# A change to a kernel

A Trainium2 kernel in Tile for eight cores. Each change is traced through the code before it is run; then its result is given, and at the end why.

## The inputs

From the reference program:

~~~python
kernel_name = 'mk_seq_postln_d1_jaxref_r4_a7640d'
_drawn_inputs = setup_float32
def setup_float32(seed: int=0):
    np.random.seed(seed)
    _w = jnp.asarray
    def _L0_attn_setup():
        import jax, jax.numpy as jnp
        import numpy as np
        B, S, D, H = (2, 512, 512, 16)
        HD = D // H
        key = jax.random.key(0)
        kx, kq, kk, kv, ko = jax.random.split(key, 5)
        scale = 1.0 / np.sqrt(D)
        return {'x': jax.random.normal(kx, (B, S, D), dtype=jnp.float32), 'wq': jax.random.normal(kq, (D, D), dtype=jnp.float32) * scale, 'wk': jax.random.normal(kk, (D, D), dtype=jnp.float32) * scale, 'wv': jax.random.normal(kv, (D, D), dtype=jnp.float32) * scale, 'wo': jax.random.normal(ko, (D, D), dtype=jnp.float32) * scale}
    _L0_attn_in = _L0_attn_setup()
    def _L0_ffn_setup():
        import jax, jax.numpy as jnp
        import numpy as np
        RANK = 64
        SCALING = 1.0 / RANK
        TEMPERATURE = 1.0
        key = jax.random.key(0)
        k_x, k_a, k_b, k_w = jax.random.split(key, 4)
        B_, S, D = (4, 512, 512)
        E, R, O = (8, RANK, 512)
        x = jax.random.normal(k_x, (B_, S, D), dtype=jnp.float32)
        A = jax.random.normal(k_a, (E, R, D), dtype=jnp.float32) * (1.0 / np.sqrt(D))
        Bw = jax.random.normal(k_b, (E, O, R), dtype=jnp.float32) * 0.02
        Wr = jax.random.normal(k_w, (E, D), dtype=jnp.float32) * (1.0 / np.sqrt(D))
        br = jnp.zeros((E,), dtype=jnp.float32)
        return {'x': x, 'A': A, 'B': Bw, 'Wr': Wr, 'br': br}
    _L0_ffn_in = _L0_ffn_setup()
    _d = {'L0_attn_x': _L0_attn_in['x'], 'L0_attn_wq': _L0_attn_in['wq'], 'L0_attn_wk': _L0_attn_in['wk'], 'L0_attn_wv': _L0_attn_in['wv'], 'L0_attn_wo': _L0_attn_in['wo'], 'L0_ffn_A': _L0_ffn_in['A'], 'L0_ffn_B': _L0_ffn_in['B'], 'L0_ffn_Wr': _L0_ffn_in['Wr'], 'L0_ffn_br': _L0_ffn_in['br']}
    _x0 = _d['L0_attn_x']
    _d['L0_attn_x'] = jax.random.normal(jax.random.fold_in(jax.random.key(0), 1), (4, 1024, 512), dtype=_x0.dtype)
    del _x0
    return _d
def setup_float32(seed=0):
    import zlib
    import numpy as np
    out = dict(_drawn_inputs(seed))
    spreads = {'L0_ffn_br': (0.0, 0.8)}
    factors = {'L0_ffn_A': 8.0, 'L0_ffn_B': 8.0, 'L0_ffn_Wr': 8.0}
    for name, (base, spread) in spreads.items():
        noise = np.random.default_rng([zlib.crc32(name.encode()), seed]).standard_normal(out[name].shape)
        drawn = base * np.exp(spread * noise) if base else spread * noise
        out[name] = jnp.asarray(drawn.astype(out[name].dtype))
    for name, factor in factors.items():
        out[name] = (out[name] * factor).astype(out[name].dtype)
    return out
def setup_inputs():
    return {k: jnp.asarray(v).astype(jnp.bfloat16) for k, v in setup_float32(0).items()}
~~~

## The kernel

This version passes the check below.

~~~python
import concourse.bass as bass
import concourse.tile as tile
from concourse import mybir
from concourse.masks import make_identity
from concourse.replica_groups import get_cc_xor_peer_info
BF = mybir.dt.bfloat16
F32 = mybir.dt.float32
U32 = mybir.dt.uint32
ACT = mybir.ActivationFunctionType
OP = mybir.AluOpType
GROUP = [list(range(8))]
NQT = 4
SHIFT = 56.0
Z_MIN, Z_MAX = 1e-25, 1e36
ARMS = 128
PBUFS = 28
PRIO_PV = (40, 40, 42, 30)
PRIO_POST = (41, 41.5, 43)
LAT = 0.19
def input_shard_spec():
    return {
        "L0_attn_wo": ("hbm", ("core_a", "core_b")),
        "L0_ffn_A": ("hbm", None, ("core_a", "core_b")),
        "L0_ffn_B": (("core_a", "core_b"), "hbm", None),
    }
def kernel(tc, ins, outs):
    from contextlib import ExitStack
    with ExitStack() as ctx:
        Kernel(tc, ins, outs, ctx).run()
class Op:
    def __init__(self, eng, dur, fn, deps, prio, pool, n, rel):
        self.eng, self.dur, self.fn, self.prio = eng, dur, fn, prio
        self.deps = [(d, LAT) if isinstance(d, Op) else d for d in deps if d is not None]
        self.pool, self.n, self.rel = pool, n, rel
        self.end = None
class Plan:
    def __init__(self):
        self.ops, self.seq = [], 0
    def op(self, eng, dur, fn, deps=(), prio=100, pool=None, n=1, rel=()):
        o = Op(eng, dur, fn, deps, prio, pool, n, rel)
        o.idx = len(self.ops)
        self.ops.append(o)
        return o
    def run(self, bufs, scores, exps, idle, start=0.0):
        free = {}
        allocs = {p: [] for p in bufs}
        todo = list(self.ops)
        is_score = {o: k for k, o in enumerate(scores)}
        nxt = 0
        while todo:
            best, ready = None, []
            while nxt < len(scores) and scores[nxt].end is not None:
                nxt += 1
            for o in todo:
                t = max(free.get(o.eng, start), start)
                ok = True
                for d, lat in o.deps:
                    if d.end is None:
                        ok = False
                        break
                    t = max(t, d.end + (lat if d.eng != o.eng else 0.0 if o.eng == "P" else 0.1))
                if not ok:
                    continue
                if o.pool:
                    al, nb = allocs[o.pool], bufs[o.pool]
                    for j in range(o.n):
                        i = len(al) + j - nb
                        if i >= 0:
                            r = al[i]
                            if r is None or r.end is None:
                                ok = False
                                break
                            t = max(t, r.end + LAT)
                    if not ok:
                        continue
                if o.eng == "P" and o not in is_score and 1 <= nxt < len(scores):
                    k = nxt
                    e0 = exps[k - 1][0]
                    if e0.end is not None:
                        due = e0.end
                    else:
                        pend = [e for q in exps[:k] for e in q if e.end is None]
                        due = free.get("A", start) + 0.91 * (pend.index(e0) + 1)
                        if scores[k - 1].end is not None:
                            due = max(due, scores[k - 1].end + 0.91)
                    if all(d.end is not None for d, _ in scores[k].deps if d is not e0 and d.eng != "A"):
                        if t + o.dur > due + 0.22 and t >= due - 0.9:
                            t = max(t, due + 0.01) + 0.35
                key = (t, o.prio, o.idx)
                if nxt >= len(scores):
                    ready.append((t, o))
                if best is None or key < best[0]:
                    best = (key, o)
            assert best is not None, "nothing can run"
            (t, _, _), o = best
            if nxt >= len(scores) and o.eng in "PV" and o.prio > 20:
                for t2, c in ready:
                    if c.eng == o.eng and c.prio <= 20 and t2 < t + o.dur - 0.05 and (best[0][2] == o.idx or t2 < t):
                        t, o = t2, c
                        break
            if o.eng == "P":
                gap = t - free.get("P", start)
                if nxt >= len(scores):
                    idle(int((gap - 0.1) / 0.33), True)
                elif nxt > 0 and gap > 0.3:
                    al, nb = allocs["m"], bufs["m"]
                    if all(r is not None and r.end is not None and r.end + LAT < t - gap for r in al[-nb:]):
                        idle(int((gap - 0.1) / 0.14), False)
            o.start, o.end = t, t + o.dur
            free[o.eng] = o.end
            if o.pool:
                al = allocs[o.pool]
                for j in range(o.n):
                    al.append(o.rel_ops[j])
            todo.remove(o)
            o.fn()
        return max(o.end for o in self.ops)
class Kernel:
    def __init__(self, tc, ins, outs, ctx):
        self.tc, self.nc, self.ins, self.out = tc, tc.nc, ins, outs[0]
        self.per = ctx.enter_context(tc.sbuf_pool(name="per", bufs=1))
        self.wk = ctx.enter_context(tc.sbuf_pool(name="wk", bufs=2))
        self.pp = ctx.enter_context(tc.sbuf_pool(name="pp", bufs=PBUFS))
        self.ps = ctx.enter_context(tc.psum_pool(name="ps", bufs=3))
        self.pm = ctx.enter_context(tc.psum_pool(name="pm", bufs=2))
        self.plan = Plan()
        self.t = {}
    def load(self):
        nc, per, ins = self.nc, self.per, self.ins
        x = ins["L0_attn_x"]
        w = {n: ins["L0_attn_" + n][:, :].rearrange("(t p) d -> p t d", p=128) for n in ("wq", "wk", "wv")}
        self.xs = per.tile([128, 4, 512], BF, name="xs")
        self.wraw = {n: per.tile([128, 2, 512], BF, name="raw" + n) for n in ("wq", "wk")}
        self.rraw = per.tile([128, 4, 128], BF, name="rraw")
        E = mybir.EngineType
        for arm in self.tc.SwitchCoreId([E.SP, E.Activation], n=ARMS):
            b, h = arm.logical % 8 // 2, arm.logical % 2
            xv = x[b, h * 512 : h * 512 + 512, :].rearrange("(t p) d -> p t d", p=128)
            j, ic = arm.logical % 2, arm.logical % 8 // 2
            cols = slice(ic * 128, ic * 128 + 128)
            nc.sync.dma_start(out=self.xs[:, 0, :], in_=xv[:, 0, :])
            nc.scalar.dma_start(out=self.xs[:, 1, :], in_=xv[:, 1, :])
            nc.sync.dma_start(out=self.wraw["wk"][:, 0, :], in_=w["wk"][:, 0, :])
            nc.scalar.dma_start(out=self.wraw["wq"][:, 0, :], in_=w["wq"][:, 0, :])
            nc.sync.dma_start(out=self.xs[:, 2:4, :], in_=xv[:, 2:4, :])
            for n in ("wk", "wq"):
                nc.sync.dma_start(out=self.wraw[n][:, 1, :], in_=w[n][:, 1, :])
            nc.sync.dma_start(out=self.rraw[:, 0:2, :], in_=w["wv"][:, 2 * j : 2 * j + 2, cols])
            for m, n in ((2, "wk"), (3, "wq")):
                nc.sync.dma_start(out=self.rraw[:, m, :], in_=w[n][:, 2 + j, cols])
        self.zero = per.tile([128, 512], BF, name="zero")
        nc.vector.memset(self.zero[:], 0.0)
        self.ident = per.tile([128, 128], BF, name="ident")
        make_identity(nc, self.ident[:])
        self.lraw = per.tile([128, 3, 2, 128], BF, name="lraw")
        nc.sync.dma_start(out=self.lraw[:, 0], in_=ins["L0_attn_wo"][:, :].rearrange("(t p) j -> p t j", p=128))
        nc.sync.dma_start(out=self.lraw[:, 1], in_=ins["L0_ffn_A"][:, :, :].rearrange("e r d -> (e r) d").rearrange("(t p) j -> p t j", p=128))
        for e in range(2):
            nc.sync.dma_start(out=self.lraw[:, 2, :, e * 64 : e * 64 + 64], in_=ins["L0_ffn_B"][e, :, :].rearrange("(t p) r -> p t r", p=128))
        self.wrs = per.tile([8, 512], BF, name="wrs")
        nc.sync.dma_start(out=self.wrs[:], in_=ins["L0_ffn_Wr"][:, :])
        self.brow = per.tile([1, 8], BF, name="brow")
        nc.sync.dma_start(out=self.brow[:], in_=ins["L0_ffn_br"][:].rearrange("(a e) -> a e", a=1))
        self.br = per.tile([128, 8], BF, name="br")
        nc.sync.dma_start(out=self.br[:], in_=ins["L0_ffn_br"][:].partition_broadcast(128))
        self.xT = [per.tile([128, 4, 256], BF, name=f"xT{i}") for i in range(2)]
        self.wT = {n: [per.tile([128, 4, 128], BF, name=f"{n}T{g}") for g in range(2)] for n in ("wq", "wk")}
        self.rmine = per.tile([128, 4, 128], BF, name="rmine")
        self.rall8 = per.tile([128, 8, 4, 128], BF, name="rall8")
        self.qT = [[per.tile([128, 256], BF, name=f"qT{g}{i}") for i in range(2)] for g in range(4)]
        self.kT = [[per.tile([128, 512], BF, name=f"kT{i}{g}") for g in range(4)] for i in range(2)]
        self.vA = [[per.tile([128, 2, 16, 33], BF, name=f"vA{i}{c}") for c in range(2)] for i in range(2)]
        for c in range(2):
            nc.gpsimd.memset(self.vA[0][c][:, :, :, 32:33], 1.0)
        self.lmine = per.tile([128, 3, 256], BF, name="lmine")
        self.lall = per.tile([128, 8, 3, 256], BF, name="lall")
        self.ones = per.tile([1, 128], BF, name="ones")
        nc.gpsimd.memset(self.ones[:], 1.0)
        self.WrT = per.tile([128, 4, 8], BF, name="WrT")
        self.iota = per.tile([128, 8], F32, name="iota")
        nc.gpsimd.iota(self.iota[:], pattern=[[1, 8]], base=0, channel_multiplier=0, allow_small_or_imprecise_dtypes=True)
        self.mhalf = per.tile([128, 1], F32, name="mhalf")
        nc.gpsimd.memset(self.mhalf[:], -0.5)
        self.rall = per.tile([128, NQT, 16, 1], F32, name="rall")
        self.flag = per.tile([128, 5], F32, name="flag")
        self.flags = per.tile([128, 8], F32, name="flags")
        nc.gpsimd.memset(self.flags[:], 0.0)
        self.flagb = per.tile([128, 2], BF, name="flagb")
        nc.gpsimd.memset(self.flagb[:], 1.0)
        self.flagi = per.tile([1, 1], mybir.dt.int32, name="flagi")
        self.ao = [per.tile([128, 16, 32], BF, name=f"ao{i}") for i in range(NQT)]
        self.ga = [per.tile([128, 8, 512], BF, name=f"ga{i}") for i in range(NQT)]
    def op(self, *a, **kw):
        return self.plan.op(*a, **kw)
    def psum(self, pool, shape, dt):
        if pool == "m":
            return self.pm.tile(shape, dt, name="m", tag="m")
        return self.ps.tile(shape, dt, name="s", tag="s", offset=0)
    def through_psum(self, pe, shape, dt, cost, evacs, deps, prio, pool="m", parts=1):
        box = []
        def fill(i):
            if i == 0:
                box.append(self.psum(pool, shape, dt))
            pe(*box, *([i] if parts > 1 else []))
        p = first = self.op("P", cost / parts, lambda: fill(0), deps, prio, pool)
        for i in range(1, parts):
            p = self.op("P", cost / parts, (lambda i=i: fill(i)), [p], prio - 0.5)
        outs = [self.op(e, c, (lambda f=f: f(box[0])), [p], prio) for e, c, f in evacs]
        first.rel_ops = [outs[-1]]
        return outs
    def copy(self, eng, out, in_):
        if eng == "A":
            self.nc.scalar.copy(out, in_)
        else:
            self.nc.vector.tensor_copy(out, in_)
    def transposes(self, blocks, evacs, deps, prio, pool="m"):
        n = len(blocks)
        def pe(t):
            for j, b in enumerate(blocks):
                self.nc.tensor.transpose(t[:, j, :], b(), self.ident[:])
        return self.through_psum(pe, [128, n, 128], BF, 0.068 * n, evacs, deps, prio, pool)
    def tx(self, tt, deps, prio, pool="m", eng="V"):
        blocks = [(lambda dc=dc: self.xs[:, tt, dc * 128 : dc * 128 + 128]) for dc in range(4)]
        f = lambda t: self.copy(eng, self.xT[tt // 2][:, :, tt % 2 * 128 : tt % 2 * 128 + 128], t[:])
        return self.transposes(blocks, [(eng, 0.33 if eng == "V" else 0.48, f)], deps, prio, pool)
    def tw(self, n, j, deps, prio, pool="m", eng="V"):
        blocks = [(lambda ic=ic: self.wraw[n][:, j, ic * 128 : ic * 128 + 128]) for ic in range(4)]
        f = lambda t: self.copy(eng, self.wT[n][j][:], t[:])
        return self.transposes(blocks, [(eng, 0.33 if eng == "V" else 0.48, f)], deps, prio, pool)
    def weight(self, n, g, ic):
        if g < 2:
            return self.wT[n][g][:, ic, :]
        return self.rall8[:, 2 * ic + g - 2, 2 if n == "wk" else 3, :]
    def wv(self, ic):
        return self.rall8[:, 2 * ic : 2 * ic + 2, 0:2, :]
    def share(self, mine, every, sem, deps):
        def send():
            cc = self.cc
            inc = cc.remote_dma_broadcast_einops(every, mine, remote_sem=cc.sems[sem], local_sem=cc.sems[14], repeat="R p f -> S p R f")
            cc.wait_inc(cc.sems[sem], inc, acquire=[every])
        return self.op("G", 0.1, send, deps, 1)
    def rest_t(self, deps, prio):
        blocks = [(lambda j=j: self.rraw[:, j, :]) for j in range(4)]
        done = self.transposes(blocks, [("V", 0.33, lambda t: self.copy("V", self.rmine[:], t[:]))], deps, prio)
        return (self.share(self.rmine[:].rearrange("p m f -> p (m f)"), self.rall8[:].rearrange("p r m f -> p r (m f)"), 12, done), 5.0)
    def proj(self, n, g, i, deps, prio, pool="m", eng="V"):
        dst = self.qT[g][i][:] if n == "wq" else self.kT[0][g][:, 256 * i : 256 * i + 256]
        def pe(t, part):
            for ic in (2 * part, 2 * part + 1):
                self.nc.tensor.matmul(t[:], lhsT=self.weight(n, g, ic), rhs=self.xT[i][:, ic, :], start=(ic == 0), stop=(ic == 3))
        f = lambda t: self.copy(eng, dst, t[:])
        return self.through_psum(pe, [128, 256], F32, 0.52, [(eng, 0.33, f)], deps, prio, pool, 2)
    def vproj(self, c, deps, prio):
        def pe(t, part):
            for ic in (part,):
                self.nc.tensor.matmul(
                    t[:],
                    lhsT=self.xT[c // 2][:, ic, c % 2 * 128 : c % 2 * 128 + 128],
                    rhs=self.wv(ic),
                    start=(ic == 0),
                    stop=(ic == 3),
                )
        f = lambda t: self.copy("V", self.vA[0][c // 2][:, c % 2, :, 0:32], t[:].rearrange("p (h d) -> p h d", d=32))
        return self.through_psum(pe, [128, 512], F32, 1.06, [("V", 0.6, f)], deps, prio, parts=4)
    def exchange(self, src, dst, sem, deps):
        def send():
            for arm in self.tc.SwitchCoreId([mybir.EngineType.Pool], n=ARMS):
                to = get_cc_xor_peer_info(arm.logical, 1, node_id_4=arm.node_id_4)
                self.cc.remote_dma(
                    dst, src, remote_sem=self.cc.sems[sem], local_sem=self.cc.sems[13], pid=to.peer_pid, routing_id=to.peer_routing_id, dma_engine_mask=to.peer_dma_mask
                )
        def wait():
            for arm in self.tc.SwitchCoreId([mybir.EngineType.Pool], n=ARMS):
                to = get_cc_xor_peer_info(arm.logical, 1, node_id_4=arm.node_id_4)
                self.cc.wait_inc(self.cc.sems[sem], bin(to.peer_dma_mask).count("1"), acquire=[dst])
        return (self.op("G", 0.1, lambda: (send(), wait()), deps, 1), 2.6)
    def late_t(self, deps, prio):
        blocks = [(lambda m=m, t=t: self.lraw[:, m, t, :]) for m in range(3) for t in range(2)]
        def f(t):
            tv = t[:].rearrange("p (m t) o -> p m (t o)", m=3)
            self.copy("V", self.lmine[:, 0:2, :], tv[:, 0:2, :])
            self.nc.vector.tensor_scalar(out=self.lmine[:, 2, :], in0=tv[:, 2, :], scalar1=1.0 / 64.0, scalar2=None, op0=OP.mult)
        done = self.transposes(blocks, [("V", 0.6, f)], deps, prio)[-1]
        return [(self.share(self.lmine[:].rearrange("p m f -> p (m f)"), self.lall[:].rearrange("p r m f -> p r (m f)"), 4, [done]), 7.5)]
    def late(self, m, j):
        return self.lall[:, 2 * j : 2 * j + 2, m, :]
    def wr_t(self, deps, prio):
        def pe(t):
            for dc in range(4):
                self.nc.tensor.transpose(t[:, dc, :], self.wrs[:, dc * 128 : dc * 128 + 128], self.ident[0:8, 0:8])
        return self.through_psum(pe, [128, 4, 8], BF, 0.15, [("V", 0.1, lambda t: self.copy("V", self.WrT[:], t[:]))], deps, prio)
    def warm(self, n):
        t = self.psum("s", [128, 512], F32)
        for _ in range(n):
            self.nc.tensor.matmul(t[:], lhsT=self.zero[:, 0:128], rhs=self.zero[:], start=True, stop=True)
    def scores(self, q):
        qts, g, src, cs = q
        nq = 128 * len(qts)
        s = self.s[q] = [self.psum("s", [128, 2, len(cs), nq], F32) for _ in range(2)]
        q0 = 128 * (qts[0] % 2)
        for ci, c in enumerate(cs):
            for h in range(4):
                self.nc.tensor.matmul(
                    s[h // 2][:, h % 2, ci, :],
                    lhsT=self.kT[src][g][32 * h : 32 * h + 32, c * 128 : c * 128 + 128],
                    rhs=self.qT[g][qts[0] // 2][32 * h : 32 * h + 32, q0 : q0 + nq],
                    start=True,
                    stop=True,
                )
    def exp(self, q, u):
        qts, g, src, cs = q
        p = self.pp.tile([128, 2, len(cs), 128 * len(qts)], BF, name="p", tag="p")
        self.nc.scalar.activation(p[:], self.s[q][u][:], ACT.Exp, bias=-SHIFT)
        for ci, c in enumerate(cs):
            for j, qt in enumerate(qts):
                for h in range(2):
                    self.P[qt, g, src, c, 2 * u + h] = p[:, h, ci, j * 128 : j * 128 + 128]
    def pv_pe(self, t, qt, g, srcs, heads=range(4)):
        for h in heads:
            for src in srcs:
                for c in range(4):
                    self.nc.tensor.matmul(
                        t[:, h, :],
                        lhsT=self.P[qt, g, src, c, h],
                        rhs=self.vA[src][c // 2][:, c % 2, g * 4 + h, :],
                        start=(src == 0 and c == 0 and h == 0),
                        stop=(src == 1 and c == 3 and h == 3),
                        skip_group_check=True,
                    )
    def pv_norm(self, t, qt, g, h0=0, h1=4):
        nc = self.nc
        z = self.w([128, 4, 1], F32, "z")
        a, b = g * 4 + h0, g * 4 + h1
        r = self.rall[:, qt, a:b, :]
        nc.vector.tensor_scalar(out=z[:, h0:h1], in0=t[:, h0:h1, 32:33], scalar1=1e-30, scalar2=None, op0=OP.max)
        nc.vector.reciprocal(r, z[:, h0:h1])
        nc.vector.tensor_tensor(out=self.ao[qt][:, a:b, :], in0=t[:, h0:h1, 0:32], in1=r.to_broadcast([128, h1 - h0, 32]), op=OP.mult)
    def pv(self, qt, g, deps, prio):
        return self.through_psum(
            lambda t, part: self.pv_pe(t, qt, g, (0, 1), (part,)),
            [128, 4, 33],
            F32,
            0.85,
            [("V", 0.5, lambda t: self.pv_norm(t, qt, g))],
            deps,
            prio,
            parts=4,
        )[0]
    def pv_last(self, qt, g, own, sib, prio):
        box = []
        def first(h):
            if h == 0:
                box.append(self.psum("m", [128, 4, 33], F32))
            self.pv_pe(box[0], qt, g, (0,), [h])
        p0 = pa = self.op("P", 0.12, lambda: first(0), own, 39, "m")
        for h in range(1, 4):
            p0 = self.op("P", 0.12, (lambda h=h: first(h)), [p0], 39)
        p1 = self.op("P", 0.22, lambda: self.pv_pe(box[0], qt, g, (1,), (0, 1)), [p0, sib[0]], prio)
        p2 = self.op("P", 0.22, lambda: self.pv_pe(box[0], qt, g, (1,), (2, 3)), [p1, sib[1]], prio)
        b = self.op("V", 0.45, lambda: self.pv_norm(box[0], qt, g), [p2], prio)
        pa.rel_ops = [b]
        return b
    def all_sent(self):
        cc = self.cc
        cc.wait_inc(
            cc.sems[14],
            2 * self.nc.gpsimd.remote_dma_broadcast_local_sem_inc,
            acquire_for_writing=[self.lmine[:], self.rmine[:]],
            block_collective=True,
        )
        src = [t[:] for t in self.kT[0] + self.vA[0]]
        for arm in self.tc.SwitchCoreId([mybir.EngineType.Pool], n=ARMS):
            to = get_cc_xor_peer_info(arm.logical, 1, node_id_4=arm.node_id_4)
            cc.wait_inc(cc.sems[13], len(src) * bin(to.peer_dma_mask).count("1"), acquire_for_writing=src, block_collective=True)
    def unsafe(self):
        nc, f = self.nc, self.flag
        r = self.rall[:].rearrange("p a b c -> p (a b c)")
        nc.vector.tensor_reduce(out=f[:, 0:1], in_=r, axis=mybir.AxisListType.X, op=OP.max)
        nc.vector.tensor_reduce(out=f[:, 1:2], in_=r, axis=mybir.AxisListType.X, op=OP.min)
        nc.vector.tensor_scalar(out=f[:, 2:3], in0=f[:, 0:1], scalar1=1.0 / Z_MIN, scalar2=None, op0=OP.is_gt)
        nc.vector.tensor_scalar(out=f[:, 3:4], in0=f[:, 1:2], scalar1=1.0 / Z_MAX, scalar2=f[:, 2:3], op0=OP.is_lt, op1=OP.add)
    def send_flags(self):
        cc, sem, nc = self.cc, self.cc.sems[5], self.nc
        for arm in self.tc.SwitchCoreId([mybir.EngineType.Pool], n=ARMS):
            r = arm.logical % 8
            if r:
                to = get_cc_xor_peer_info(arm.logical, r, node_id_4=arm.node_id_4)
                cc.remote_dma(
                    self.flags[:, r : r + 1], self.flag[:, 3:4], remote_sem=sem, pid=to.peer_pid, routing_id=to.peer_routing_id, dma_engine_mask=to.peer_dma_mask
                )
            else:
                nc.gpsimd.tensor_copy(self.flags[:, 0:1], self.flag[:, 3:4])
                cc.wait_inc(sem, self.from_all(arm), acquire=[self.flags[:]])
    def from_all(self, arm):
        masks = [get_cc_xor_peer_info(arm.logical ^ q, q, node_id_4=arm.node_id_4).peer_dma_mask for q in range(1, 8)]
        return sum(bin(m).count("1") for m in masks)
    def any_flag(self):
        nc = self.nc
        nc.vector.tensor_reduce(out=self.flag[:, 4:5], in_=self.flags[:], axis=mybir.AxisListType.X, op=OP.max)
        nc.vector.tensor_copy(self.flagb[:, 0:1], self.flag[:, 4:5])
        t = self.bank(1)
        nc.tensor.matmul(t[0:1, 0:1], lhsT=self.flagb[:, 0:1], rhs=self.flagb[:, 1:2], start=True, stop=True)
        nc.vector.tensor_copy(self.flagi[:], t[0:1, 0:1])
    def gather(self, qb, o):
        ga, cc, sem, nc = self.ga[qb], self.cc, self.cc.sems[qb], self.nc
        ov = self.out[:, :, :].rearrange("a (h t p) d -> t p a h d", p=128, h=2)
        E = mybir.EngineType
        engines = [E.Pool, E.SP] + ([E.Activation] if qb == NQT - 1 else [])
        for arm in self.tc.SwitchCoreId(engines, n=ARMS):
            r = arm.logical % 8
            if r:
                to = get_cc_xor_peer_info(arm.logical, r, node_id_4=arm.node_id_4)
                cc.remote_dma(
                    ga[:, r, :], o[:], remote_sem=sem, pid=to.peer_pid, routing_id=to.peer_routing_id, dma_engine_mask=to.peer_dma_mask
                )
            else:
                nc.sync.dma_start(out=ov[qb, :, 0, 0], in_=o[:])
                inc = self.from_all(arm)
                cc.wait_inc(sem, inc, acquire=[ga[:]])
                q2 = nc.scalar if qb == NQT - 1 else nc.sync
                q2.dma_start(out=ov[qb, :, 0, 1], in_=ga[:, 1, :])
                nc.sync.dma_start(out=ov[qb, :, 1], in_=ga[:, 2:4, :])
                q2.dma_start(out=ov[qb, :, 2], in_=ga[:, 4:6, :])
                nc.sync.dma_start(out=ov[qb, :, 3], in_=ga[:, 6:8, :])
    def w(self, shape, dt, name):
        return self.wk.tile(shape, dt, name=name, tag=name)
    def norm(self, d, y, o, deps, prio, eng="G"):
        nc = self.nc
        st = lambda: d[y + "st"]
        def stats():
            d[y + "st"] = self.w([128, 6], F32, "st")
            d[y + "mv"] = self.w([128, 2], F32, "mv")
            d[y + "rs"] = self.w([128, 2], F32, "rs")
            nc.vector.bn_stats(d[y + "st"][:], d[y][:])
            nc.vector.bn_aggr(d[y + "mv"][:], d[y + "st"][:])
        def rstd():
            rs = d[y + "rs"]
            nc.gpsimd.tensor_scalar(out=rs[:, 0:1], in0=d[y + "mv"][:, 1:2], scalar1=1e-5, scalar2=None, op0=OP.add)
            nc.gpsimd.tensor_tensor(out=rs[:, 1:2], in0=rs[:, 0:1], in1=self.mhalf[:], op=OP.pow)
        def fin():
            d[o] = self.w([128, 512], BF, o)
            (nc.gpsimd if eng == "G" else nc.vector).tensor_scalar(
                out=d[o][:], in0=d[y][:], scalar1=d[y + "mv"][:, 0:1], scalar2=d[y + "rs"][:, 1:2], op0=OP.subtract, op1=OP.mult
            )
        a = self.op("V", 0.85, stats, deps, prio)
        b = self.op("G", 0.8, rstd, [a], prio)
        return self.op(eng, 2.1 if eng == "G" else 0.46, fin, [b], prio)
    def mm4(self, t, lhs, m, start=True, js=range(4), stop=True):
        for j in js:
            rhs = self.WrT[:, j, :] if m is None else self.late(m, j)
            self.nc.tensor.matmul(t[:, :], lhsT=lhs[:, j, :], rhs=rhs, start=(start and j == js[0]), stop=(stop and j == 3))
    def flip(self, d, src, dst, deps, prio):
        def f(t):
            d[dst] = self.w([128, 4, 128], BF, dst)
            self.copy("V", d[dst][:], t[:])
        blocks = [(lambda j=j: d[src][:, j * 128 : j * 128 + 128]) for j in range(4)]
        return self.transposes(blocks, [("V", 0.34, f)], deps, prio)[-1]
    def turn(self, d, qt, js, deps, prio, eng="V"):
        def f(t):
            if js[0] == 0:
                d["aT"] = self.w([128, 4, 128], BF, "aT")
            self.copy(eng, d["aT"][:, js[0] : js[-1] + 1, :], t[:])
        blocks = [(lambda j=j: self.ao[qt][:, 4 * j : 4 * j + 4, :].rearrange("p h d -> p (h d)")) for j in js]
        return self.transposes(blocks, [(eng, 0.08 + 0.065 * len(js), f)], deps, prio)[-1]
    def router_steps(self, d, with_bias):
        nc = self.nc
        def rt1():
            if with_bias:
                d["l"] = self.w([128, 8], F32, "l")[:]
            for n, dt, c in (("mx", F32, 8), ("ix", U32, 8), ("ixf", F32, 1), ("nm", F32, 1), ("e", F32, 8), ("se", F32, 2)):
                d[n] = self.w([128, c], dt, n)
            d["oh"] = self.w([128, 8, 1], F32, "oh")
            if with_bias:
                nc.vector.tensor_tensor(out=d["l"], in0=d["lp"][:], in1=self.br[:], op=OP.add)
            else:
                d["l"] = d["lp0"][:, 0:8]
        def rt2():
            nc.vector.max(d["mx"][:], d["l"])
            nc.vector.tensor_scalar(out=d["nm"][:], in0=d["mx"][:, 0:1], scalar1=-1.0, scalar2=None, op0=OP.mult)
        def rt3():
            nc.vector.max_index(d["ix"][:], d["mx"][:], d["l"])
            nc.vector.tensor_copy(d["ixf"][:], d["ix"][:, 0:1])
        def rte():
            nc.scalar.activation(d["e"][:], d["l"], ACT.Exp, bias=d["nm"][:], accum_out=d["se"][:, 0:1])
        def rt4():
            nc.vector.reciprocal(d["se"][:, 1:2], d["se"][:, 0:1])
            nc.vector.tensor_scalar(
                out=d["oh"][:, :, 0], in0=self.iota[:], scalar1=d["ixf"][:], scalar2=d["se"][:, 1:2], op0=OP.is_equal, op1=OP.mult
            )
        return rt1, rt2, rte, rt3, rt4
    def router(self, d, lg, prio, with_bias):
        rt1, rt2, rte, rt3, rt4 = self.router_steps(d, with_bias)
        l = self.op("V", 0.1 if with_bias else 0.01, rt1, [lg], prio)
        m = self.op("V", 0.3, rt2, [l], prio)
        e = self.op("A", 0.3, rte, [m], -20)
        i = self.op("V", 0.2, rt3, [m], prio)
        oh = self.op("V", 0.3, rt4, [e, i], prio)
        return (l if with_bias else i), e, oh
    def mask(self, d, t, e0, e1):
        if e0 == 0:
            d["hm"] = self.w([128, 512], BF, "hm")
        self.nc.vector.tensor_tensor(
            out=d["hm"][:, e0 * 64 : e1 * 64].rearrange("p (e r) -> p e r", r=64),
            in0=t[:, e0 * 64 : e1 * 64].rearrange("p (e r) -> p e r", r=64),
            in1=d["oh"][:, e0:e1, :].to_broadcast([128, e1 - e0, 64]),
            op=OP.mult,
        )
    def post_body(self, qb, pvs, late, wr, prio):
        nc = self.nc
        d = {}
        at = self.turn(d, qb, range(4), pvs, prio)
        def add1(t):
            d["y"] = self.w([128, 512], F32, "y")
            nc.vector.tensor_tensor(out=d["y"][:], in0=t[:], in1=self.xs[:, qb, :], op=OP.add)
        mm = lambda lhs, m: lambda t, part: self.mm4(t[:], d[lhs], m, start=not part, js=(part,), stop=True)
        y = self.through_psum(mm("aT", 0), [128, 512], F32, 1.06, [("V", 0.61, add1)], [at] + late, prio, parts=4)[-1]
        x1 = self.norm(d, "y", "x1", [y], prio, "V")
        x1t = self.flip(d, "x1", "x1T", [x1], prio)
        def lfill():
            d["lp"] = self.psum("m", [128, 8], F32)
            self.mm4(d["lp"][:], d["x1T"], None)
        lg = self.op("P", 0.12, lfill, [x1t] + wr, prio, "m")
        l, _, oh = self.router(d, lg, prio, True)
        lg.rel_ops = [l]
        hm = self.through_psum(mm("x1T", 1), [128, 512], F32, 1.06, [("V", 0.61, lambda t: self.mask(d, t, 0, 8))], [(l, 0.0), x1t] + late, prio, parts=4)[-1]
        hm.deps.append((oh, LAT))
        ht = self.flip(d, "hm", "hT", [hm], prio)
        def add2(t):
            d["y2"] = self.w([128, 512], F32, "y2")
            nc.vector.tensor_tensor(out=d["y2"][:], in0=t[:], in1=d["x1"][:], op=OP.add)
        y2 = self.through_psum(mm("hT", 2), [128, 512], F32, 1.06, [("V", 0.61, add2)], [ht] + late, prio, parts=4)[-1]
        o = self.norm(d, "y2", "o", [y2], prio)
        self.op("G", 0.1, lambda: self.gather(qb, d["o"]), [o], 1)
    def idle(self, n, tail):
        if n <= 0:
            return
        if not tail:
            t = self.psum("m", [128, 256], F32)
        else:
            if not self.idle_tile:
                self.idle_tile.append(self.bank(2))
            t = self.idle_tile[0]
        cols = 512 if tail else 256
        for _ in range(n):
            self.nc.tensor.matmul(t[:], lhsT=self.zero[:, 0:128], rhs=self.zero[:, 0:cols], start=True, stop=True)
    def bank(self, n):
        return self.ps.tile([128, 512], F32, name=f"bank{n}", offset=2048 * n, bufs=1)
    def stage(self, d, key, cost, fn, deps, prio, n):
        def f():
            d[key] = self.bank(n)
            fn(d[key])
        return self.op("P", cost, f, deps, prio)
    def ln_tail(self, d, y, o, dep, prio, cuts):
        nc = self.nc
        def stats():
            d[y + "st"] = self.w([128, 6], F32, "st")
            d[y + "mv"] = self.w([128, 2], F32, "mv")
            d[y + "rs"] = self.w([128, 2], F32, "rs")
            d[o] = self.w([128, 512], BF, o)
            nc.vector.bn_stats(d[y + "st"][:], d[y][:, 0:512])
            nc.vector.bn_aggr(d[y + "mv"][:], d[y + "st"][:])
        def rstd():
            rs = d[y + "rs"]
            nc.gpsimd.tensor_scalar(out=rs[:, 0:1], in0=d[y + "mv"][:, 1:2], scalar1=1e-5, scalar2=None, op0=OP.add)
            nc.gpsimd.tensor_tensor(out=rs[:, 1:2], in0=rs[:, 0:1], in1=self.mhalf[:], op=OP.pow)
        def fin(a, b):
            nc.vector.tensor_scalar(
                out=d[o][:, a:b], in0=d[y][:, a:b], scalar1=d[y + "mv"][:, 0:1], scalar2=d[y + "rs"][:, 1:2], op0=OP.subtract, op1=OP.mult
            )
        a = d["stats"] = self.op("V", 0.85, stats, [dep], prio)
        b = self.op("G", 0.8, rstd, [a], prio)
        r = []
        for c0, c1 in zip(cuts, cuts[1:]):
            r.append(self.op("V", 0.12 + 0.00104 * (c1 - c0), (lambda c0=c0, c1=c1: fin(c0, c1)), [b] + r[-1:], prio))
        return r
    def flip_tail(self, d, src, dst, halves, prio):
        r = []
        for k, dep in enumerate(halves):
            def f(t, k=k):
                if k == 0:
                    d[dst] = self.w([128, 4, 128], BF, dst)
                self.copy("AV"[k], d[dst][:, 2 * k : 2 * k + 2, :], t[:])
            blocks = [(lambda j=j: d[src][:, j * 128 : j * 128 + 128]) for j in (2 * k, 2 * k + 1)]
            r.append(self.transposes(blocks, [("AV"[k], 0.28 if k == 0 else 0.2, f)], [dep] + r[-1:], prio)[-1])
        return r
    def post_tail(self, qb, pvs, free, late, wr, prio, unsafe):
        nc = self.nc
        d = {}
        def y0(t):
            nc.tensor.matmul(t[:, 0:512], lhsT=self.ident[:], rhs=self.xs[:, qb, :], start=True, stop=False)
        at0 = self.turn(d, qb, range(3), pvs[:3], 30)
        ya = self.stage(d, "y", 0.22, y0, [free, at0], 30, 3)
        yb = self.op("P", 0.65, lambda: self.mm4(d["y"], d["aT"], 0, start=False, js=range(3), stop=False), [ya, at0] + late, 30)
        at1 = self.turn(d, qb, [3], pvs[3:] + [at0], prio, "A")
        yb = self.op("P", 0.22, lambda: self.mm4(d["y"], d["aT"], 0, start=False, js=[3]), [yb, at1], prio)
        x1 = self.ln_tail(d, "y", "x1", yb, prio, (0, 256, 512))
        unsafe.deps.append((d["stats"], 0.0))
        def lfill0(t):
            nc.tensor.matmul(t[:, 0:8], lhsT=self.ones[:], rhs=self.brow[:], start=True, stop=False)
        x1t = self.flip_tail(d, "x1", "x1T", x1, prio)
        lg0 = self.stage(d, "lp0", 0.2, lfill0, [yb], prio, 4)
        lg = self.op("P", 0.12, lambda: self.mm4(d["lp0"][:, 0:8], d["x1T"], None, start=False), [lg0] + x1t + wr, prio)
        i, e, oh = self.router(d, lg, prio, False)
        hp = self.stage(d, "hp", 0.87, lambda t: self.mm4(t[:], d["x1T"], 1), [lg] + late, prio, 5)
        hm = [self.op("V", 0.35, lambda: self.mask(d, d["hp"], 0, 4), [hp, oh], prio)]
        hm.append(self.op("V", 0.35, lambda: self.mask(d, d["hp"], 4, 8), hm[:], prio))
        def y20(t):
            nc.tensor.matmul(t[:, 0:512], lhsT=self.ident[:], rhs=d["x1"][:], start=True, stop=False)
        y2a = self.stage(d, "y2", 0.22, y20, [hp], prio, 0)
        ht = self.flip_tail(d, "hm", "hT", hm, prio)
        y2b = self.op("P", 0.87, lambda: self.mm4(d["y2"], d["hT"], 2, start=False), [y2a] + ht, prio)
        o = self.ln_tail(d, "y2", "o", y2b, prio, (0, 512))
        self.op("G", 0.1, lambda: self.gather(qb, d["o"]), o, 1)
        self.op("V", 0.6, self.any_flag, [o[-1], (self.sent_flags, 5.0)], 200)
    def run(self):
        tc = self.tc
        self.idle_tile = []
        self.P, self.s = {}, {}
        self.load()
        E = mybir.EngineType
        first, second = (0, 1), (2, 3)
        quads = []
        for g, src in ((0, 0), (1, 0), (0, 1), (1, 1), (2, 0), (2, 1), (3, 0), (3, 1)):
            quads += [(first, g, src, (0, 1)), (first, g, src, (2, 3))]
        for qt in second:
            quads += [((qt,), g, src, (0, 1, 2, 3)) for g in range(4) for src in range(2)]
        def arrive(t):
            return self.op("D%.2f" % t, t, lambda: None, prio=0)
        X = [arrive(t) for t in (2.6, 3.0, 4.7)]
        WR, WO = (arrive(t) for t in (6.8, 8.6))
        WK, WQ = [arrive(3.5), arrive(5.2)], [arrive(3.9), arrive(5.7)]
        xT = [self.tx(0, [X[0]], 0, "s", "V") + self.tx(1, [X[1]], 0, "s", "A"), None]
        K, Q, KS = {}, {}, {}
        tk, tq = {}, {}
        tk[0] = self.tw("wk", 0, [WK[0]], 1, "m", "V")
        tq[0] = self.tw("wq", 0, [WQ[0]], 2, "m", "A")
        K[0, 0] = self.proj("wk", 0, 0, xT[0] + tk[0], 3, "s", "V")
        Q[0, 0] = self.proj("wq", 0, 0, xT[0] + tq[0], 3, "s", "A")
        xT[1] = self.tx(2, [X[2]], 5) + self.tx(3, [X[2]], 5)
        K[0, 1] = self.proj("wk", 0, 1, xT[1] + tk[0], 6)
        rest = self.rest_t([WR], 8)
        for g in range(1, 4):
            pr = (10, 6, 12, 20)[g]
            tk[g] = self.tw("wk", g, [WK[g]], pr) if g < 2 else [rest]
            for i in range(2):
                K[g, i] = self.proj("wk", g, i, xT[i] + tk[g], pr + 1)
            tq[g] = self.tw("wq", g, [WQ[g]], pr + 2) if g < 2 else [rest]
            Q[g, 0] = self.proj("wq", g, 0, xT[0] + tq[g], pr + 3)
        for g in range(4):
            KS[g] = self.exchange(self.kT[0][g][:], self.kT[1][g][:], 6 + g, K[g, 0] + K[g, 1])
        VS = []
        for c in range(2):
            v = self.vproj(2 * c, xT[c] + [rest], 16) + self.vproj(2 * c + 1, xT[c] + [rest], 16)
            VS += v + [self.exchange(self.vA[0][c][:].rearrange("p c h d -> p (c h d)"), self.vA[1][c][:].rearrange("p c h d -> p (c h d)"), 10 + c, v)]
        for g in range(4):
            Q[g, 1] = self.proj("wq", g, 1, xT[1] + tq[g], 60 + g)
        late = self.late_t([WO], 25)
        wr = self.wr_t([WO], 50)
        self.op("G", 0.1, self.all_sent, [(a, 8.0) for a, _ in VS[2::3] + list(KS.values())] + [(late[0][0], 12.0)], 1)
        S, X2, of = [], [], {}
        for q in quads:
            qts, g, src, cs = q
            kd = [KS[g]] if src else sum((K[g, c] for c in sorted({c // 2 for c in cs})), [])
            s = self.op("P", 0.46, (lambda q=q: self.scores(q)), kd + Q[g, qts[0] // 2], -10, "s", 2)
            es = [self.op("A", 0.91, (lambda q=q, u=u: self.exp(q, u)), [s], 0) for u in range(2)]
            s.rel_ops = es
            S.append(s)
            X2.append(es)
            for qt in qts:
                of.setdefault((qt, g), []).append(es)
        done = {}
        pvs = {}
        for qt in range(NQT):
            for g in range(4):
                es = of[qt, g]
                if (qt, g) == (3, 3):
                    pvs[qt, g] = self.pv_last(qt, g, es[0], es[1], 5)
                else:
                    pvs[qt, g] = self.pv(qt, g, es[-1] + es[-2] + VS, PRIO_PV[qt])
                for e in es:
                    done[e[0]] = done[e[1]] = pvs[qt, g]
        flat = [e for es in X2 for e in es]
        for k in range(PBUFS, len(flat)):
            flat[k].deps.append((done[flat[k - PBUFS]], LAT))
        for qt in range(NQT):
            mine = [pvs[qt, g] for g in range(4)]
            if qt < NQT - 1:
                self.post_body(qt, mine, late, wr, PRIO_POST[qt])
            else:
                unsafe = self.op("V", 0.6, self.unsafe, mine, 21)
                self.sent_flags = self.op("G", 0.1, self.send_flags, [unsafe], 50)
                self.post_tail(qt, mine, flat[61], late, wr, 20, unsafe)
        shared = self.ga + self.kT[1] + self.vA[1] + [self.lall, self.rall8, self.flags]
        with tc.collective(replica_groups=GROUP, shared_outs=[t[:] for t in shared], sems=15) as self.cc:
            with tc.manual_schedule(engines={E.PE, E.Activation, E.Pool, E.DVE, E.SP}):
                self.warm(5)
                end = self.plan.run({"m": 2, "s": 3}, S, X2, self.idle)
            unsafe = self.nc.values_load(self.flagi[0:1, 0:1], min_val=0, max_val=1 << 20, skip_runtime_bounds_check_because="a count of flags")
            with tc.If(unsafe > 0):
                self.slow()
    def slow(self):
        nc, tc, ins = self.nc, self.tc, self.ins
        kT = self.ga[0][:].rearrange("p (g t) f -> p g (t f)", g=4)
        qT = self.ga[1][:].rearrange("p (g t) f -> p g (t f)", g=4)
        self.vF, self.xF = self.ga[2], self.ga[3]
        xT = self.wk.tile([128, 4, 1024], BF, name="xF")
        with tc.For_i(0, 4, 1) as b:
            nc.gpsimd.dma_start(
                out=self.xF[:], in_=ins["L0_attn_x"][bass.ds(b, 1), :, :].rearrange("a (t p) d -> p (a t) d", p=128)
            )
            for t in range(8):
                self.slow_flip(xT[:, :, t * 128 : t * 128 + 128], self.xF[:, t, :])
            for dst, n in ((kT, "wk"), (qT, "wq")):
                for g in range(4):
                    for th in range(2):
                        m = self.psum("m", [128, 512], F32)
                        for ic in range(4):
                            nc.tensor.matmul(
                                m[:], lhsT=self.weight(n, g, ic), rhs=xT[:, ic, th * 512 : th * 512 + 512], start=(ic == 0), stop=(ic == 3)
                            )
                        nc.vector.tensor_copy(dst[:, g, th * 512 : th * 512 + 512], m[:])
            for c in range(8):
                m = self.psum("m", [128, 512], F32)
                for ic in range(4):
                    nc.tensor.matmul(
                        m[:], lhsT=xT[:, ic, c * 128 : c * 128 + 128], rhs=self.wv(ic), start=(ic == 0), stop=(ic == 3)
                    )
                nc.vector.tensor_copy(self.vF[:, c, :], m[:])
            with tc.For_i(0, 8, 1) as t:
                self.slow_tile(b, t, kT, qT)
    def slow_flip(self, out, src):
        m = self.psum("m", [128, 4, 128], BF)
        for j in range(4):
            self.nc.tensor.transpose(m[:, j, :], src[:, j * 128 : j * 128 + 128], self.ident[:])
        self.nc.vector.tensor_copy(out, m[:])
    def slow_tile(self, b, t, kT, qT):
        nc, w = self.nc, self.w
        qt = w([128, 4, 128], BF, "aT")
        nc.vector.tensor_copy(qt[:], qT[:, :, bass.ds(t * 128, 128)])
        xo = w([128, 512], BF, "hm")
        nc.vector.tensor_copy(xo[:], self.xF[:, bass.ds(t, 1), :].rearrange("p a d -> p (a d)"))
        at = w([128, 16, 32], BF, "o")
        for h in range(16):
            r0, g = 32 * (h % 4), h // 4
            sc = self.psum("s", [128, 1024], F32)
            for th in range(2):
                nc.tensor.matmul(
                    sc[:, th * 512 : th * 512 + 512],
                    lhsT=qt[r0 : r0 + 32, g, :],
                    rhs=kT[r0 : r0 + 32, g, th * 512 : th * 512 + 512],
                    start=True,
                    stop=True,
                )
            st = w([128, 4], F32, "sst")
            nc.vector.tensor_reduce(out=st[:, 0:1], in_=sc[:], axis=mybir.AxisListType.X, op=OP.max)
            nc.vector.tensor_scalar(out=st[:, 1:2], in0=st[:, 0:1], scalar1=-1.0, scalar2=None, op0=OP.mult)
            p = self.pp.tile([128, 1024], BF, name="p", tag="p")
            nc.scalar.activation(p[:], sc[:], ACT.Exp, bias=st[:, 1:2], accum_out=st[:, 2:3])
            nc.vector.reciprocal(st[:, 3:4], st[:, 2:3])
            pt = self.pp.tile([128, 8, 128], BF, name="p", tag="p")
            m = self.psum("m", [128, 8, 128], BF)
            for c in range(8):
                nc.tensor.transpose(m[:, c, :], p[:, c * 128 : c * 128 + 128], self.ident[:])
            nc.vector.tensor_copy(pt[:], m[:])
            m = self.psum("m", [128, 32], F32)
            for c in range(8):
                nc.tensor.matmul(m[:], lhsT=pt[:, c, :], rhs=self.vF[:, c, h * 32 : h * 32 + 32], start=(c == 0), stop=(c == 7))
            nc.vector.tensor_scalar(out=at[:, h, :], in0=m[:], scalar1=st[:, 3:4], scalar2=None, op0=OP.mult)
        aT = w([128, 4, 128], BF, "x1T")
        self.slow_flip(aT[:], at[:].rearrange("p h d -> p (h d)"))
        x1 = w([128, 512], BF, "x1")
        self.slow_norm(x1, lambda m: self.mm4(m, aT, 0), xo)
        x1T = w([128, 4, 128], BF, "hT")
        self.slow_flip(x1T[:], x1[:])
        d = {}
        d["lp"] = self.psum("m", [128, 8], F32)
        self.mm4(d["lp"], x1T, None)
        for f in self.router_steps(d, True):
            f()
        hp = self.psum("m", [128, 512], F32)
        self.mm4(hp, x1T, 1)
        self.mask(d, hp, 0, 8)
        hT = w([128, 4, 128], BF, "hT")
        self.slow_flip(hT[:], d["hm"][:])
        o = w([128, 512], BF, "o")
        self.slow_norm(o, lambda m: self.mm4(m, hT, 2), x1)
        nc.gpsimd.dma_start(out=self.out[bass.ds(b, 1), bass.ds(t * 128, 128), :].rearrange("a p d -> (a p) d"), in_=o[:])
    def slow_norm(self, out, mm, res):
        nc = self.nc
        m = self.psum("m", [128, 512], F32)
        mm(m)
        y = self.w([128, 512], F32, "y")
        nc.vector.tensor_tensor(out=y[:], in0=m[:], in1=res[:], op=OP.add)
        st, mv, rs = self.w([128, 6], F32, "st"), self.w([128, 2], F32, "mv"), self.w([128, 2], F32, "rs")
        nc.vector.bn_stats(st[:], y[:])
        nc.vector.bn_aggr(mv[:], st[:])
        nc.gpsimd.tensor_scalar(out=rs[:, 0:1], in0=mv[:, 1:2], scalar1=1e-5, scalar2=None, op0=OP.add)
        nc.gpsimd.tensor_tensor(out=rs[:, 1:2], in0=rs[:, 0:1], in1=self.mhalf[:], op=OP.pow)
        nc.vector.tensor_scalar(out=out[:], in0=y[:], scalar1=mv[:, 0:1], scalar2=rs[:, 1:2], op0=OP.subtract, op1=OP.mult)
~~~

## The check

Each version is built for the chip and then run in the instruction-level simulator with its race detector on. The run must end, and the outputs must be finite and agree with the reference within bounds. A version can fail by a data race, a semaphore race, a deadlock, NaN or inf, wrong values, a read of memory that it has not written, or a refusal by the build. The simulator fills memory that was never written with NaN and refuses most reads of bytes that still belong to an earlier tile. Tile gives a tile its slot at its first write; tiles of one tag take their slots in the order in which the code first writes them, while other ready work may be reordered; a deadlock over slots is found when the kernel is built. The race detector takes semaphore waits and drains, with what follows from them, as order. Queue order serves between TensorE's matmuls and transposes, except in the row-tile case below; on another engine it does not order a compute instruction's write after an earlier compute instruction's read, whatever the distance. It also counts as data races, when nothing orders them, two engines on one PSUM bank and 32-partition quadrant, reads included; two matmuls from different row tiles of one tiling mode into one bank and quadrant; and two Pool instructions in which different Q7 cores both read or both write the same 16 partitions, the cores being counted from each operand's start partition. A wait on an engine's compute instruction covers its earlier compute instructions. Most reads of SBUF or PSUM bytes last written under another tensor's name are refused, padding included.

## Change 1, to the kernel above

~~~diff
--- before.py
+++ after.py
@@ -14,8 +14,8 @@
 Z_MIN, Z_MAX = 1e-25, 1e36
 ARMS = 128
 PBUFS = 28
-PRIO_PV = (40, 40, 42, 30)
-PRIO_POST = (41, 41.5, 43)
+PRIO_PV = (27, 27.5, 28, 30)
+PRIO_POST = (41, 41.5, 36)
 LAT = 0.19
 def input_shard_spec():
     return {
@@ -119,7 +119,7 @@
     def __init__(self, tc, ins, outs, ctx):
         self.tc, self.nc, self.ins, self.out = tc, tc.nc, ins, outs[0]
         self.per = ctx.enter_context(tc.sbuf_pool(name="per", bufs=1))
-        self.wk = ctx.enter_context(tc.sbuf_pool(name="wk", bufs=2))
+        self.wk = ctx.enter_context(tc.sbuf_pool(name="wk", bufs=4))
         self.pp = ctx.enter_context(tc.sbuf_pool(name="pp", bufs=PBUFS))
         self.ps = ctx.enter_context(tc.psum_pool(name="ps", bufs=3))
         self.pm = ctx.enter_context(tc.psum_pool(name="pm", bufs=2))
@@ -188,6 +188,7 @@
         self.flagb = per.tile([128, 2], BF, name="flagb")
         nc.gpsimd.memset(self.flagb[:], 1.0)
         self.flagi = per.tile([1, 1], mybir.dt.int32, name="flagi")
+        self.xTF = per.tile([128, 4, 1024], BF, name="xTF")
         self.ao = [per.tile([128, 16, 32], BF, name=f"ao{i}") for i in range(NQT)]
         self.ga = [per.tile([128, 8, 512], BF, name=f"ga{i}") for i in range(NQT)]
     def op(self, *a, **kw):
@@ -703,7 +704,7 @@
         kT = self.ga[0][:].rearrange("p (g t) f -> p g (t f)", g=4)
         qT = self.ga[1][:].rearrange("p (g t) f -> p g (t f)", g=4)
         self.vF, self.xF = self.ga[2], self.ga[3]
-        xT = self.wk.tile([128, 4, 1024], BF, name="xF")
+        xT = self.xTF
         with tc.For_i(0, 4, 1) as b:
             nc.gpsimd.dma_start(
                 out=self.xF[:], in_=ins["L0_attn_x"][bass.ds(b, 1), :, :].rearrange("a (t p) d -> p (a t) d", p=128)
~~~

### Trace

1. The diff, hunk by hunk.
 - `PRIO_PV` (40,40,42,30) becomes (27,27.5,28,30) and `PRIO_POST[2]` 43 becomes 36. This alters the emission order in `Plan.run`, so tags "m", "s" and "p" and all `w(...)` tags are touched.
 - `wk` goes from 2 to 4 slots per tag.
 - A new `self.xTF`, [128,4,1024] BF, 8192 bytes per partition, sits in `per`.
 - `slow()` uses `self.xTF` in place of the `wk` tile tagged "xF".

2. SBUF space in bytes per partition, small tiles rounded to 32.
 - `per`: xs 4096, raw 4096, rraw 1024, zero 1024, ident 256, lraw 1536, wrs 1024, brow+br 64, xT 4096, wT 4096, rmine 1024, rall8 8192, qT 4096, kT 8192, vA 8448, lmine 1536, lall 12288, ones 256, WrT 64, iota 32, mhalf 32, rall 256, flag/flags/flagb/flagi 128, xTF 8192, ao 4096, ga 32768. The sum is 110912.
 - `pp`: 28 × 2048 = 57344, since both [2,2,256] and [2,4,128] in BF are 2048.
 - `wk`: aT, x1, x1T, hm, hT and o are 6144; y and y2 are 4096; thirteen small tags take 416. That is 10656, times 4 = 42624.
 - Total 210880. The Trainium skill's SBUF page gives about 208 KiB usable, so about 1,950 bytes remain. Rounding small tiles to 64 would add about 1920 and still fit. Keeping "xF" in a four-slot pool would not have fitted; the move prevents that.

3. Who writes xTF before it is read? `slow_flip(xT[:, :, t*128:...], ...)` for t = 0..7 covers columns 0..1023 of all four planes. Only then do `rhs=xT[:, ic, th*512:...]` and `lhsT=xT[:, ic, c*128:...]` read it. The shape and dtype equal the old tile's. Its slot is its own, with no other writer. The old tile was also first written inside the `For_i`; only the creation point moved outside the If.

4. Can the new order deadlock on "p"? 64 exps use 28 slots. `flat[k].deps.append((done[flat[k - PBUFS]], LAT))` makes exp 28 follow the PV that frees exp 0, which is pv(0,0)/pv(1,0). Exp 40 waits for exp 12's PVs and exp 63 for flat[35], which is pv(2,0). The earliest group, g=0, needs quads 0,1,4,5, flat up to 11, well under 28. The new priorities only bring the PVs earlier.

5. Can "m" deadlock? `r is None or r.end is None` refuses a third allocation until the evacuation two back has been emitted. pv_last holds one slot while waiting on exps 62 and 63. Those wait on score 31, which uses "s", and on pv(2,0), prio 28. pv(2,0)'s exps come far earlier than flat[60], so there is no loop. Post 2 at 36 now beats `first` at 39; it can take m slots only briefly, each evacuated by V.

6. Does `idle` or `bank(n)` collide in "s"? Bank 2 and bank 3 overlap a two-bank slot that score 31 may hold. Its exp needs pv(2,0) on PE. At the old priority 42 that could come late; at 28 it is emitted sooner. The first tail matmul waits on the exp, not on later PE work. Row tiles: each head h writes a 2048-byte slice, one whole bank per row tile, as before.

7. Do the `wk` tags hold under interleaved posts? PVs of qt 2 now outrank posts 0 and 1 (41, 41.5), so more posts may overlap. x1, hm, aT, hT, x1T and o are each allocated at most four times in the planned part, so nothing waits. mv and rs are allocated eight times, but each lives only from `stats` to `fin`, at most one live per post. Slot reuse there is tracked by Tile with semaphores across V and G.

8. Does gather's source need a wait? `remote_dma(ga[:, r, :], o[:], remote_sem=sem, ...)` has no local_sem. With four "o" slots, the four sources no longer share bytes in the planned part.

9. Could Pool block? Core 0's `wait_inc(sem, inc)` comes in a gather that depends on all of that query tile's PVs, hence on every exchange already sent. Each qb has its own semaphore, flags use sem 5, and the plan is the same on all cores, so their queues agree. `all_sent` depends on the shares and exchanges, whatever the priority.

10. Do values change? Matmul order inside one accumulation stays chained by `[p]`. In pv_pe, `start` falls only on h=0 of a fresh m bank, and interleaved groups lie in different banks. The arithmetic is the same.

11. Weighing: no data, semaphore or value fault was found. The riskiest items are the SBUF total, closed at 210880 against about 212,800, and the new order for "p" and "m", closed by the `flat[k].deps` line and the `r.end is None` test. The forecast is a pass, with the thin space margin as the main doubt.

Verdict before the run: it passes the check (chance of passing: 85 in 100).

### Result

The version passed the check.

## Why change 1 passed

A near version deadlocked:

~~~text
concourse.bass_interp.DeadlockException: Deadlock detected!
Tile x1_4515 (needed by I-4516, InstTensorScalarPtr from kernel.py::442) is waiting for a slot of tag 'x1' (without tag= or offset=, a tile's tag is its name) of pool 'wk' (bufs=2); all of that tag's slots are held by x1_4113, x1_4226.
If the tiles on a line above must be live at the same time, raise bufs= for their tag or give some of them another tag.
Core 0, ins I-4521, InstTensorTensor from kernel.py::530 deadlocked waiting for instruction I-4516, InstTensorScalarPtr from kernel.py::442 to start in instruction I-4521
[cut]
~~~

From that version to this one:

~~~diff
--- before.py
+++ after.py
@@ -120,5 +120,5 @@
         self.tc, self.nc, self.ins, self.out = tc, tc.nc, ins, outs[0]
         self.per = ctx.enter_context(tc.sbuf_pool(name="per", bufs=1))
-        self.wk = ctx.enter_context(tc.sbuf_pool(name="wk", bufs=2))
+        self.wk = ctx.enter_context(tc.sbuf_pool(name="wk", bufs=4))
         self.pp = ctx.enter_context(tc.sbuf_pool(name="pp", bufs=PBUFS))
         self.ps = ctx.enter_context(tc.psum_pool(name="ps", bufs=3))
@@ -189,4 +189,5 @@
         nc.gpsimd.memset(self.flagb[:], 1.0)
         self.flagi = per.tile([1, 1], mybir.dt.int32, name="flagi")
+        self.xTF = per.tile([128, 4, 1024], BF, name="xTF")
         self.ao = [per.tile([128, 16, 32], BF, name=f"ao{i}") for i in range(NQT)]
         self.ga = [per.tile([128, 8, 512], BF, name=f"ga{i}") for i in range(NQT)]
@@ -704,5 +705,5 @@
         qT = self.ga[1][:].rearrange("p (g t) f -> p g (t f)", g=4)
         self.vF, self.xF = self.ga[2], self.ga[3]
-        xT = self.wk.tile([128, 4, 1024], BF, name="xF")
+        xT = self.xTF
         with tc.For_i(0, 4, 1) as b:
             nc.gpsimd.dma_start(
~~~

`Plan.run` models slots for "m" and "s" alone; it never counts `wk` tiles, and `manual_schedule` keeps its order. `x1` is written by `fin` on VectorE and read last by `add2`, also on VectorE. With `PRIO_PV` 27, 27.5 and 28 and `PRIO_POST[2]` 36, post 2 can overtake posts 0 and 1 at 41 and 41.5. With two slots, its `x1` write can then stand ahead of the `add2` that frees one.

The near version's message shows this: `x1_4515`, needed by I-4516, found `x1_4113` and `x1_4226` holding both slots. I-4521, an InstTensorTensor, waited for I-4516 to start. Counted in the printed code, line 442 is the `tensor_scalar` of `fin` in `norm`, and line 530 is the `tensor_tensor` of `add2` in `post_body`. An `add2` only five instructions after the `fin` cannot belong to the same post, whose router, mask and matmuls lie between, so it is an older post's.

`bufs=4` gives `x1` one slot for each of the NQT = 4 posts, so the plan never reuses one. The `xTF` hunks make room: "xF" in a four-slot `wk` would bring the total to 235456 bytes, over the about 212,800 usable; with `xTF` it is 210880. The larger layout was not run.

In the kernel before the change, PVs of query tile 2 at 42 and post 2 at 43 ranked behind posts 0 and 1, and the order planned from those priorities passed with two slots. The rule comes from the code and the message.

On a chip. No chip run of this version is shown, and a pass in the simulator leaves that open.

The trace in hindsight. The forecast was right. Step 7 decided it: `x1` and its like are "each allocated at most four times", one slot each. It did not show that two slots fail, and step 11 ranked the SBUF total and the "p" and "m" order as riskiest instead of `wk`.

Step 4 is false in "The new priorities only bring the PVs earlier": query tile 3 keeps 30 for its groups 0 to 2, which ranked first against 40, 40 and 42 and now ranks last behind 27, 27.5 and 28. Exps 28 to 63 wait on PVs up to `flat[35]`, none of tile 3, so the conclusion stands.

Step 2 recounts to 110912 + 57344 + 42624 = 210880. The pass settles the doubts over space and over "p" and "m" deadlock.

To carry over. When priorities change in a hand-planned order whose planner models only some pools, count for each unmodelled tag how many tiles are live when the next is written on an in-order engine, and compare with `bufs`. When raising `bufs`, add up what every tag of that pool then costs.
